# A change to a kernel

A Trainium2 kernel in raw Bass. Each change is traced through the code before it is run; then its result is given, and at the end why.

## The inputs

From the reference program:

~~~python
kernel_name = 'mk_xattn_ffn_d1_seqx_r8_c3f5f6'
~~~

The reference program's inputs, by name, type and shape:

~~~text
x: float32 [4, 512, 128]
ctx_1024: float32 [4, 77, 128]
mask_BxS2_bf0: bool [4, 77]
L0_xattn_Wq: float32 [128, 128]
L0_xattn_bq: float32 [128]
L0_xattn_Wk: float32 [128, 128]
L0_xattn_bk: float32 [128]
L0_xattn_Wv: float32 [128, 128]
L0_xattn_bv: float32 [128]
L0_xattn_Wo: float32 [128, 128]
L0_xattn_bo: float32 [128]
L0_ffn_w_r1: float32 [128, 32]
L0_ffn_b_r1: float32 [32]
L0_ffn_w_r2: float32 [32, 8]
L0_ffn_b_r2: float32 [8]
L0_ffn_w_h1: float32 [128, 32]
L0_ffn_b_h1: float32 [32]
L0_ffn_w_h2: float32 [32, 1]
L0_ffn_b_h2: float32 [1]
L0_ffn_expert_w1: float32 [8, 256, 64]
L0_ffn_expert_b1: float32 [8, 64]
L0_ffn_expert_w2: float32 [8, 64, 384]
L0_ffn_expert_b2: float32 [8, 384]
L0_ffn_w_s1: float32 [256, 64]
L0_ffn_b_s1: float32 [64]
L0_ffn_w_s2: float32 [64, 384]
L0_ffn_b_s2: float32 [384]
L0_ffn_shared_weight: float32 []
L0_ffn_w_f1: float32 [128, 256]
L0_ffn_b_f1: float32 [256]
L0_ffn_w_f2: float32 [256, 128]
L0_ffn_b_f2: float32 [128]
L0_ffn_integration_weight: float32 [128]
L0_ffn_mu: float32 [128]
~~~

## The kernel

This version passes the check below. Parts that the changes do not touch are left out, as marked.

~~~python
from contextlib import ExitStack
import numpy as np
import concourse.bass as bass
from concourse import mybir
F32 = mybir.dt.float32
F32R = mybir.dt.float32r
BF16 = mybir.dt.bfloat16
U32 = mybir.dt.uint32
U8 = mybir.dt.uint8
ACT = mybir.ActivationFunctionType
ALU = mybir.AluOpType
AX_X = mybir.AxisListType.X
P = 128
B, S, D = 4, 512, 128
KL = 77
NH, DH = 16, 8
NG = 4
NS = 4
ROWS = 32
ONE_ROW = 3 * DH
MAX_ROW = ONE_ROW + 1
NT = S // P
E, H = 8, 64
NK = E * H // P
NB = B
ONE_UNIT = H
LAST = 2 * NB - 1
NEG = -float(2 ** 100)
EPS = 1e-5
DT = 0.1
EXP_LN, GELU_TANH, SOFTPLUS = 6, 10, 24
G_BANKS = 3
PT_TILES = 2 * NS
WARM_PRODUCTS = (8, 6)
MASK_ORDER = (("m", 0), ("m", 1), ("h", 0), ("m", 2), ("h", 1), ("l", 0), ("m", 3), ("h", 2), ("l", 1), ("h", 3), ("l", 2), ("l", 3))
POOL_CLEARS = 8
KEYS_CLEARED = 5
C_IDENT, C_EXPERT, C_ONEHOT, C_LO_Q, C_LO_K, C_SPLIT1, C_SPLIT2, C_RANK, C_END = 0, 128, 132, 133, 134, 135, 136, 137, 145
V_B1, V_BS1, V_BF1, V_BF2, V_MU, V_IW, V_BH1, V_BR1, V_END = 0, 4, 5, 7, 8, 9, 10, 11, 16
def shape_constants():
    c = np.zeros((P, C_END), np.float32)
    p = np.arange(P)
    c[:, C_IDENT:C_IDENT + P] = np.eye(P)
    for k in range(NK):
        c[:, C_EXPERT + k] = E - (2 * k + p // H)
    c[:, C_ONEHOT] = np.where(p < 3 * E, E - p % E, -1)
    c[:, C_RANK:C_RANK + E] = E - np.arange(E)
    part = p % ROWS // DH
    c[:, C_LO_Q] = np.where(part == 2, 1, 0)
    c[:, C_LO_K] = np.where(part == 1, 1, 0)
    c[:, C_SPLIT1] = np.where(p >= E, -1, 0)
    c[:, C_SPLIT2] = np.where(p >= 2 * E, -1, 0)
    return c
PLACES = {
# ... lines 55 to 65 left out
SETUP = {
# ... lines 67 to 74 left out
FIRST_FFN = {
# ... lines 76 to 79 left out
STEP = 24
FFN_PLACES = {
# ... lines 82 to 90 left out
TAIL = (("h1", "f1a", "f1b"), ("h2", "f2"))
LAST_FFN = {
# ... lines 93 to 96 left out
ENGINES = ("pe", "act", "dve", "pool")
PAIRED = {"sc": (0, -0.9)}
STAGE_COUNT = {"q": NG, "S": NG * NT, "sc": NH, "exp": NH, "pv": NG, "bc": 4, "kproj": NG, "kput": NG, "warm": 2}
# ... lines 100 to 103 left out
        for stage, (at, pitch) in table.items():
# ... lines 105 to 115 left out
def act_steps(stage, i, k):
    if stage == "tail":
        return len(TAIL[k]) * len(parts(i))
    if stage in ("gt", "halves"):
        return 1 if i < NB else 3 if (stage, i, k) == ("gt", LAST, 2) else 2
    return {"ln1r": 2, "cols": 3, "wka": 3, "vecs": 2, "ctxT": 1, "kput": 2, "kproj": 1, "setup2": 1, "xT": 1, "q": 1, "mT": 1, "exp": 1, "ev": 2, "o2r": 2,
            "x2T": 1, "r1": 1, "lge": 1, "bc": 1, "w1": NK + 1, "sp": 1}.get(stage, 0)
def dve_steps(stage, i, k):
    if stage == "mix":
        return (3, 4, 7)[k] if i < NB else (4, 5, 9 if i < LAST else 12)[k]
    if stage == "fin":
        return len(parts(i))
    if stage == "tail":
        return 2 * len(parts(i))
    if stage == "bc":
        return k % 2
    if stage == "halves":
        return 1 if i < NB else 2
    return {"ln1": 9, "ln1x": 8, "clear": 10, "prep": 7, "kproj": 3, "vproj": 1, "setup2": 13, "q": 1, "S": 1, "norm": 3,
            "o": 10, "o2x": 8, "lg": 12, "lgx": 4, "round": 2, "mask": 3 * NK}.get(stage, 0)
def pool_steps(stage, i, k):
    return {"xbo": 1, "w1split": 2, "lgx": 4, "w2split": 2, "ones": NG, "vput": NG}.get(stage, 0)
def parts(s):
    return [slice(0, S)] if s < 2 * NB - 1 else [slice(0, S // 2), slice(S // 2, S)]
def quarters(part):
    width = (part.stop - part.start) // NT
    return [slice(part.start + width * i, part.start + width * (i + 1)) for i in range(NT)]
def folded(part):
    return slice(part.start // NT, part.stop // NT)
class Done:
    def __init__(self, order, steps, total=0):
        self.before, self.steps = {}, steps
        for stage in order:
            self.before[stage] = total
            total += steps(*stage)
    def __call__(self, stage, b, k=0, i=None):
        return self.before[(stage, b, k)] + (self.steps(stage, b, k) if i is None else i)
def bank_jobs(order):
    jobs, used, turn = {}, [0] * G_BANKS, 0
    for stage, b, k in order:
# ... lines 156 to 161 left out
        elif stage in ("cols", "vecs", "ctxT", "kproj", "vproj", "xT", "q", "mT", "S", "o", "x2T", "r1", "lg", "bc"):
# ... lines 163 to 171 left out
def xattn_moe_kernel(nc, x, ctx, mask, Wq, bq, Wk, bk, Wv, bv, Wo, bo, w_r1, b_r1, w_r2, b_r2, w_h1, b_h1,
# ... lines 173 to 178 left out
    with ExitStack() as stack:
        def sb(name, shape, dt=F32):
            return stack.enter_context(nc.sbuf_tensor(name, shape, dt))
        def sem(name):
            return stack.enter_context(nc.semaphore(name))
        cst = sb("cst", [P, C_END])
        ident = cst[:, C_IDENT:C_IDENT + P]
        ident_bf = sb("ident_bf", [P, P], BF16)
        ones = sb("ones", [P, P])
# ... lines 188 to 195 left out
        taken = sb("taken", [P, 2, S], F32R)
        qs = sb("qs", [P, 2, NG, S], F32R)
        KB = sb("KB", [P, B, NG, NS, KL], F32R)
        VO = sb("VO", [P, 2, NS, NG, 2, ROWS])
# ... lines 200 to 212 left out
        m_tok = sb("m_tok", [P, 2, NT, P])
        mT = sb("mT", [P, 2, S], F32R)
        PT = sb("PT", [P, PT_TILES, S])
# ... lines 216 to 221 left out
        w_r1_sb = sb("w_r1_sb", [P, D // 4])
        w_r2_sb = sb("w_r2_sb", [P, NT, E])
        br2_row = sb("br2_row", [P, E])
        hr = sb("hr", [P, S // NT])
        logits = sb("logits", [P, NT, E])
        mx = sb("mx", [P, 2, NT])
        pick = sb("pick", [P, NT, E])
        rest = sb("rest", [P, NT, E])
        wk = sb("wk", [P, 6, NT])
        idxf = sb("idxf", [P, 2, NT])
        diag_w = sb("diag_w", [P, 2, NT, P])
        diag_i = sb("diag_i", [P, 2, NT, P], BF16)
        vec_rows = sb("vec_rows", [V_END, P])
        cols = sb("cols", [P, V_END])
        half = sb("half", [P, 4])
        bh2 = sb("bh2", [P, 1])
        shw = sb("shw", [P, 3])
        w1_hi = sb("w1_hi", [P, 2, NK + 1, P], F32R)
        w1_lo = sb("w1_lo", [P, 2, NK + 1, P], F32R)
        w2_hi = sb("w2_hi", [P, NK + 1, 3 * D], F32R)
        w2_lo = sb("w2_lo", [P, NK + 1, 3 * D], F32R)
        b2_hi = sb("b2_hi", [3 * E, 3 * D], BF16)
        b2_s = sb("b2_s", [P, 3 * D], BF16)
        wf1_sb = sb("wf1_sb", [P, 2 * D])
        wf2_sb = sb("wf2_sb", [P, 2, D])
        wh1_sb = sb("wh1_sb", [P, D // 4])
        wh2_col = sb("wh2_col", [P, 1])
        wh2_sb = sb("wh2_sb", [P, NT, P])
        xT = sb("xT", [P, NB, S])
        Wb = sb("Wb", [P, 2, NB, S])
        Ib = sb("Ib", [P, 2, NB, S], BF16)
        OH = sb("OH", [P, 2, NB, S], BF16)
        hid = sb("hid", [P, NK + 1, S])
        w2_in = hid[:].rearrange("p j s -> p (j s)")[:, 0:(NK + 1) * 3 * D].rearrange("p (j o) -> p j o", o=3 * D)
        masked = sb("masked", [P, NK, S])
        staged = masked[:].rearrange("p j s -> p (j s)")
        w1_in = staged[:, 0:2 * (NK + 1) * P].rearrange("p (f j n) -> p f j n", f=2, j=NK + 1)
        b2_rep = staged[0:3 * E, 3 * S:3 * S + 3 * D]
        shared_hi = sb("shared_hi", [P, S], F32R)
        keys_split = Wb[:].rearrange("p u b s -> p (u b s)")[:, 0:2 * B * KL].rearrange("p (i b k) -> p i b k", i=2, b=B)
        mask_hi = qs[:].rearrange("p u g s -> p (u g) s")
        mask_lo = KB[:].rearrange("p b g j k -> p (b g j k)")[:, 0:2 * NK * S].rearrange("p (u s) -> p u s", s=S)
        shared_lo = taken[:, 0, :]
        vT = VO[:].rearrange("p u j g h r -> p (u j g h r)").rearrange("p (b n) -> p b n", b=B)
        flat = [t[:].rearrange("p u t d -> p u (t d)") for t in (xn, m_tok)]
        st_b, st_g = [flat[0][:, 0, :], xnT[:, 1, :]], [flat[1][:, u, :] for u in range(2)]
        st_a = [t[:].rearrange("p g j r -> p (g j r)") for t in (WqA, WkA)]
        acc_g, acc_a = oT[:], xnT[:, 0, :]
        nerr, tmp = ctx_tok[:].rearrange("p b d -> p (b d)"), W_att[:].rearrange("p w d -> p (w d)")
        x_lo = mT[:, 1, :]
        v_hi, v_lo = taken[:, 1, :], mT[:, 0, :]
        xnext, hh = PT[:, 2, :], flat[0][:, 1, :]
        fh = diag_w[:].rearrange("p u t d -> p u (t d)")
        th, rf, zf = rden, PT[:, 0, :], PT[:, 1, :]
        bank = [stack.enter_context(nc.psum_tensor(f"bank{i}", [P, 512], F32)) for i in range(8)]
        G = bank[0:3]
        ST = bank[3:6]
        PV = bank[6:8]
        CT = [[bank[3], bank[4], bank[5]], [bank[6], bank[7], bank[2]]]
        const_in, vec_in, attw_in, ctx_in, proj_in, ffnw_in = (
            sem(n) for n in ("const_in", "vec_in", "attw_in", "ctx_in", "proj_in", "ffnw_in"))
        x_in = [sem(f"x_in{b}") for b in range(B)]
        out_done = sem("out_done")
        max_in = sem("max_in")
        act_done, dve_done, pool_done = sem("act_done"), sem("dve_done"), sem("pool_done")
        bank_full = [sem(f"bank_full{i}") for i in range(G_BANKS)]
        scores_full, pv_done, stream_full = sem("scores_full"), sem("pv_done"), sem("stream_full")
        block = stack.enter_context(nc.Block())
        N_VEC, N_ATT, N_CTX, N_PROJ, N_FFN = 9, 5, 1, 5, 25
        def chunks(s):
            return 2 if s < NB else 3
        def chunk_order(s, k):
            return [0, 2, 1] if (s, k) == (LAST, 2) else [0, 1, 2][:chunks(s)] if k < 2 else [1, 2, 0] if s >= NB else [1, 0]
        def chunk_no(s, k, q):
            if k == 2 and q < chunks(s):
                q = chunk_order(s, k).index(q)
            return sum(3 * chunks(i) for i in range(s)) + k * chunks(s) + q
        def read_by(key):
            kind, b, *k = key
            if kind in ("cols", "vecs", "ctxT", "xT", "mT", "x2T", "r1", "bc"):
                return act_done, act_at(*key)
            if kind in ("kproj", "vproj", "q", "S"):
# ... lines 304 to 312 left out
        before = {}
# ... lines 314 to 318 left out
        def await_product(eng, key):
            i, n = jobs[key]
            eng.wait_ge(bank_full[i], n + 1)
            return G[i]
        @block.sync
        def _(sp):
            def load(dst, src, signal):
                with nc.allow_non_contiguous_dma(reason="small parameters"):
                    sp.dma_start(dst, src).then_inc(signal, 16)
            def row(v):
                return v.rearrange("(a n) -> a n", a=1)
            load(x_tok[:, 0], x[0].rearrange("(t p) d -> p t d", p=P), x_in[0])
# ... lines 331 to 334 left out
            load(qk_rows[0:NG], bq.rearrange("(j g d) -> g j d", j=NS, g=NG), attw_in)
            load(qk_rows[NG:2 * NG], bk.rearrange("(j g d) -> g j d", j=NS, g=NG), attw_in)
            load(mask_words[:], row(mask), attw_in)
            load(Wv_sb, Wv, proj_in)
            load(bv_row[:], bv.partition_broadcast(KL), proj_in)
            load(Wo_sb, Wo, proj_in)
            load(bo_row[:], bo.partition_broadcast(P), proj_in)
            load(br2_row[:], b_r2.partition_broadcast(P), proj_in)
            load(x_tok[:, 1], x[1].rearrange("(t p) d -> p t d", p=P), x_in[1])
            sp.wait_ge(pool_done, 4)
            load(vec_rows[V_B1:V_B1 + 4, :], e_b1.rearrange("(k e) h -> k (e h)", e=2), vec_in)
            load(vec_rows[V_BS1:V_BS1 + 1, 0:H], row(b_s1), vec_in)
            load(vec_rows[V_BF1:V_BF1 + 2, :], b_f1.rearrange("(a n) -> a n", a=2), vec_in)
            load(vec_rows[V_BF2:V_BF2 + 1, :], row(b_f2), vec_in)
            load(vec_rows[V_MU:V_MU + 1, :], row(mu), vec_in)
            load(vec_rows[V_IW:V_IW + 1, :], row(iw), vec_in)
            for v, at in ((b_h1, V_BH1), (b_r1, V_BR1)):
                load(vec_rows[at:at + 1, :].rearrange("a (r n) -> a r n", r=NT), row(v).unsqueeze(1).to_broadcast([1, NT, D // 4]), vec_in)
            load(shw[:, 0:1], shared_weight.partition_broadcast(P), vec_in)
            for b in range(2, B):
                load(x_tok[:, b], x[b].rearrange("(t p) d -> p t d", p=P), x_in[b])
            load(w_r1_sb[:], w_r1, ffnw_in)
            for r in range(NT):
                load(w_r2_sb[ROWS * r:ROWS * (r + 1), r], w_r2, ffnw_in)
            for f in range(2):
                load(w1_in[:, f, 0:NK].rearrange("c j (e h) -> c (j e) h", e=2), e_w1.rearrange("e (f c) h -> f c e h", f=2)[f], ffnw_in)
                for r in range(2):
                    load(w1_in[:, f, NK, r * H:(r + 1) * H], w_s1.rearrange("(f c) h -> f c h", f=2)[f], ffnw_in)
            load(w2_in[:, 0:NK], e_w2.rearrange("(k e) h o -> (e h) k o", e=2), ffnw_in)
            load(w2_in[0:H, NK], w_s2, ffnw_in)
            load(w2_in[ONE_UNIT:ONE_UNIT + 1, NK], row(b_s2), ffnw_in)
            for r in range(3):
                load(b2_rep[r * E:(r + 1) * E], e_b2, ffnw_in)
            load(wf1_sb[:], w_f1, ffnw_in)
            load(wf2_sb[:], w_f2.rearrange("(a c) n -> c a n", a=2), ffnw_in)
            load(wh1_sb[:], w_h1, ffnw_in)
            for r in range(NT):
                load(wh2_col[ROWS * r:ROWS * (r + 1)], w_h2, ffnw_in)
            load(bh2[:], b_h2.partition_broadcast(P), ffnw_in)
            for b in range(B):
                sp.wait_ge(act_done, act_at("mT", b))
                for j in range(NS):
                    sp.dma_start(qs[ROWS * j + MAX_ROW:ROWS * j + MAX_ROW + 1, b % 2, :, :].bitcast(F32),
                                 mT[NG * j:NG * (j + 1), b % 2, :].bitcast(F32)).then_inc(max_in, 16)
            for b in range(B):
                cut = parts(NB + b)
                for h, part in enumerate(cut):
                    sp.wait_ge(dve_done, dve_at("fin", NB + b, 0, h + 1))
                    tiles = slice(part.start // P, part.stop // P)
                    sp.dma_start(out[b].rearrange("(t p) d -> p t d", p=P)[:, tiles], x_tok[:, b, tiles]).then_inc(out_done, 16)
            sp.wait_ge(out_done, 16 * sum(len(parts(NB + b)) for b in range(B)))
        @block.gpsimd
        def _(pool):
            n = [0]
            def step(ins):
                ins.then_inc(pool_done, 1)
                n[0] += 1
                if n[0] > 1:
                    pool.wait_ge(pool_done, n[0] - 1)
            def clears():
                tiles = [vec_rows[:], w2_in[:, NK], w_r2_sb[:], wh2_sb[:], KB[:].bitcast(F32), VO[:], m_tok[:], b2_s[:]]
                assert len(tiles) == POOL_CLEARS
                for t in tiles:
                    step(pool.memset(t, 0.0))
                pool.wait_ge(const_in, 16)
                step(pool.tensor_copy(ident_bf[:], ident))
            clears()
            for stage, b, k in order["pool"]:
                if stage == "w1split":
                    pool.wait_ge(ffnw_in, 16 * N_FFN)
                    step(pool.tensor_copy(w1_hi[:], w1_in))
                    pool.wait_ge(pool_done, n[0])
                    step(pool.tensor_tensor(w1_lo[:], w1_in, w1_hi[:].bitcast(F32), ALU.subtract))
                elif stage == "w2split":
                    pool.wait_ge(ffnw_in, 16 * N_FFN)
                    step(pool.tensor_copy(w2_hi[:], w2_in))
                    pool.wait_ge(pool_done, n[0])
                    step(pool.tensor_tensor(w2_lo[:], w2_in, w2_hi[:].bitcast(F32), ALU.subtract))
                elif stage == "ones":
                    pool.wait_ge(pool_done, POOL_CLEARS)
                    for g in range(NG):
                        step(pool.memset(VO[:, :, :, g, 1, DH * g:DH * (g + 1)], 1.0))
                elif stage == "vput":
                    pool.wait_ge(dve_done, dve_at("vproj", 0))
                    if b >= 2:
                        pool.wait_ge(pv_done, NG * (b - 1))
                    for g in range(NG):
                        step(pool.tensor_copy(VO[0:KL, b % 2, :, g, 0, DH * g:DH * (g + 1)],
                                              values[:, b].rearrange("p (j g d) -> p j g d", j=NS, g=NG)[:, :, g, :]))
                elif stage == "xbo":
                    pool.wait_ge(proj_in, 16 * N_PROJ)
                    pool.wait_ge(dve_done, dve_at("ln1x", b))
                    step(pool.tensor_tensor(x_tok[:, b], x_tok[:, b], bo_row[:].unsqueeze(1).to_broadcast([P, NT, D]), ALU.add))
                elif stage == "lgx":
                    pool.wait_ge(dve_done, dve_at("lgx", b))
                    if b > 0:
                        pool.wait_ge(act_done, act_at("bc", b - 1, 3))
                    eye = ident.unsqueeze(1).to_broadcast([P, NT, P])
                    for slot in range(2):
# ... lines 434 to 438 left out
        def _(pe):
            def open_bank(key):
                if key in before:
                    pe.wait_ge(*read_by(before[key]))
                return G[jobs[key][0]]
            def full(key, last):
                last.then_inc(bank_full[jobs[key][0]], 1)
            def ffn_stage(stage, s, k):
                c, second = s % NB, s >= NB
                if stage == "w1":
                    if s == 0:
                        pe.wait_ge(pool_done, pool_at("w1split", 0))
                    pe.wait_ge(dve_done, dve_at("halves", s))
                    for j in range(NK + 1):
# ... lines 453 to 459 left out
                elif stage == "w2":
# ... lines 461 to 467 left out
                    if n >= 2:
                        so, ko = (n - 2) // 3, (n - 2) % 3
                        pe.wait_ge(act_done, act_at("sp", so, ko))
                        pe.wait_ge(act_done, act_at("gt", so, ko))
                    if n == 0:
                        pe.wait_ge(pool_done, pool_at("w2split", 0))
                    if k == 0:
                        pe.wait_ge(dve_done, dve_at("round", s))
                    for q in chunk_order(s, k):
                        t = CT[n % 2][q]
                        o = D * (1, 2, 0)[q]
                        if k > 0:
                            pe.matmul(t[:], lhsT=b2_s[:, o:o + D], rhs=OH[:, k - 1, c, :], start=True, stop=False)
                            units = [(j, mask_hi[:, (k - 1) * NK + j, :], mask_lo[:, (k - 1) * NK + j, :]) for j in range(NK)]
                        else:
                            units = [(NK, shared_hi[:], shared_lo)]
                        first = k > 0 and q == chunk_order(s, k)[0]
                        for j, hi, lo in units:
                            if first:
                                pe.wait_ge(dve_done, dve_at("mask", s, k - 1, MASK_ORDER.index(("h", j)) + 1))
                            pe.matmul(t[:], lhsT=w2_hi[:, j, o:o + D], rhs=hi, start=(k == 0), stop=False)
                            pe.matmul(t[:], lhsT=w2_lo[:, j, o:o + D], rhs=hi, start=False, stop=False)
                        for j, hi, lo in units:
                            if first:
                                pe.wait_ge(dve_done, dve_at("mask", s, k - 1, MASK_ORDER.index(("l", j)) + 1))
                            last = pe.matmul(t[:], lhsT=w2_hi[:, j, o:o + D], rhs=lo, start=False, stop=(j == units[-1][0]))
                        last.then_inc(stream_full, 1)
                elif stage == "tail" and k == 0:
                    for h, part in enumerate(parts(s)):
                        pe.wait_ge(dve_done, dve_at("mix", s, 2) - len(parts(s)) + h + 1)
                        t = open_bank(("h1", s, h))
                        for i, quarter in enumerate(quarters(part)):
                            last = pe.matmul(t[ROWS * i:ROWS * (i + 1), folded(part)], lhsT=wh1_sb[:], rhs=xnext[:, quarter], start=True, stop=True)
                        full(("h1", s, h), last)
                        for name, lhsT in (("f1a", wf1_sb[:, 0:D]), ("f1b", wf1_sb[:, D:2 * D])):
# ... lines 503 to 523 left out
            for stage, b, k in order["pe"]:
# ... lines 525 to 530 left out
                elif stage == "vecs":
                    pe.wait_ge(vec_in, 16 * N_VEC)
                    full((stage, b, k), pe.transpose(t[:, 0:V_END], vec_rows[:], ident[0:V_END, 0:V_END]))
                elif stage == "ctxT":
                    pe.wait_ge(const_in, 16)
                    pe.wait_ge(ctx_in, 16 * N_CTX)
                    for i in range(B):
                        last = pe.transpose(t[:, i * KL:(i + 1) * KL], ctx_tok[0:KL, i, :], ident[0:KL, 0:KL])
# ... lines 539 to 545 left out
                elif stage == "vproj":
                    pe.wait_ge(proj_in, 16 * N_PROJ)
                    for i in range(B):
                        last = pe.matmul(t[0:KL, i * D:(i + 1) * D], lhsT=ctxT[:, i * KL:(i + 1) * KL], rhs=Wv_sb, start=True, stop=True)
# ... lines 550 to 578 left out
                elif stage == "sc":
# ... lines 580 to 584 left out
                    pe.matmul(ST[n % 3][0:KL, :], lhsT=KB[:, b, g, j, :], rhs=qs[:, b % 2, g, :],
                              start=True, stop=True).then_inc(scores_full, 1)
                elif stage == "pv":
                    if k == 0:
                        pe.wait_ge(pool_done, pool_at("vput", b))
                    if b > 0 and k == 0:
                        pe.wait_ge(dve_done, dve_at("norm", b - 1))
# ... lines 592 to 608 left out
                elif stage == "r1":
                    if b == 0:
                        pe.wait_ge(ffnw_in, 16 * N_FFN)
                    pe.wait_ge(act_done, act_at("x2T", b))
                    for i in range(NT):
# ... lines 614 to 618 left out
                elif stage == "bc":
                    pe.wait_ge(pool_done, pool_at("lgx", b, 0, k + 1))
                    if k % 2 == 0:
                        last = pe.matmul(t[:], lhsT=ones[:], rhs=diag_w[:, k // 2], start=True, stop=True)
# ... lines 623 to 628 left out
        def _(act):
            n = [0]
            def step(ins):
                ins.then_inc(act_done, 1)
                n[0] += 1
                if n[0] > 1:
                    act.wait_ge(act_done, n[0] - 1)
            def settle():
                act.wait_ge(act_done, n[0])
            def rstd(r):
                step(act.activation(rs[:, r, 0, :], rs[:, r, 3, :], ACT.Ln))
                settle()
                step(act.activation(rs[:, r, 1, :], rs[:, r, 0, :], ACT.Exp, scale=-0.5))
            loaded = [None]
            def functions(chosen):
                if loaded[0] != chosen:
                    act.add_instruction(mybir.InstLoadActFuncSet(name=nc.get_next_instruction_name(), act_func_set_id=chosen, ins=[], outs=[]))
                    loaded[0] = chosen
# ... lines 647 to 649 left out
            for stage, b, k in order["act"]:
# ... lines 651 to 665 left out
                elif stage == "wka":
                    act.wait_ge(attw_in, 16 * N_ATT)
                    act.wait_ge(dve_done, dve_at("clear", 0, 0, 2))
                    wv = Wk_sb.rearrange("p (j g d) -> p g j d", j=NS, g=NG)
# ... lines 670 to 677 left out
                elif stage in ("kproj", "q"):
                    t = await_product(act, (stage, b, k))
                    act.wait_ge(act_done, act_at("cols", 0))
                    use = splits.index((stage, b, k))
                    if use >= 2:
# ... lines 683 to 687 left out
                elif stage == "kput":
                    act.wait_ge(dve_done, dve_at("kproj", 0, k, 1))
                    act.wait_ge(pool_done, KEYS_CLEARED)
                    for j in (0, 1):
                        r = slice(ROWS * j, ROWS * (j + 1))
# ... lines 693 to 733 left out
                elif stage == "halves":
# ... lines 735 to 738 left out
                    else:
                        await_product(act, ("w1", s - 1, NK))
                    if s >= NB:
                        act.wait_ge(dve_done, dve_at("tail", c, 1))
# ... lines 743 to 745 left out
                elif stage == "w1":
                    s = b
                    if s > 0:
                        act.wait_ge(dve_done, dve_at("mask", s - 1, 1))
                        act.wait_ge(dve_done, dve_at("round", s - 1))
                    else:
                        act.wait_ge(pool_done, pool_at("w2split", 0))
                    for j in range(NK + 1):
                        t = await_product(act, (stage, s, j))
                        rows = slice(0, P if j < NK else H)
                        step(act.activation(hid[rows, j, :], t[rows, :], ACT.Gelu, bias=cols[rows, V_B1 + j:V_B1 + j + 1]))
                elif stage == "tail" and k == 0:
                    s = b
                    if s > 0:
                        await_product(act, ("f2", s - 1, 0))
                    for h, part in enumerate(parts(s)):
                        t = await_product(act, ("h1", s, h))
                        step(act.activation(hh[:, folded(part)], t[:, folded(part)], ACT.Gelu, bias=cols[:, V_BH1:V_BH1 + 1]))
                        for a, name in enumerate(("f1a", "f1b")):
                            t = await_product(act, (name, s, h))
                            step(act.activation(fh[:, a, part], t[:, part], ACT.Gelu, bias=cols[:, V_BF1 + a:V_BF1 + a + 1]))
                elif stage == "tail":
                    s = b
                    if s > 0:
                        act.wait_ge(dve_done, dve_at("tail", s - 1, 1))
                    for h, part in enumerate(parts(s)):
                        t = await_product(act, ("h2", s, h))
                        step(act.activation(th[:, part], t[:, part], ACT.Tanh, bias=half[:, 0:1], scale=0.5))
                        t = await_product(act, ("f2", s, h))
                        step(act.activation(rf[:, part], t[:, part], ACT.Identity, bias=cols[:, V_BF2:V_BF2 + 1]))
                elif stage == "gt":
                    s, u = b, (3 * b + k) % 2
                    if 3 * s + k >= 2:
                        act.wait_ge(dve_done, dve_at("mix", (3 * s + k - 2) // 3, (3 * s + k - 2) % 3))
                    if (s, k) == (LAST, 2):
                        act.wait_ge(stream_full, chunk_no(s, k, 2) + 1)
                        step(act.activation(st_a[u], CT[u][2][:], ACT.Tanh, scale=0.5))
                        act.wait_ge(stream_full, chunk_no(s, k, 1) + 1)
                        for part in parts(s):
                            step(act.activation(st_g[u][:, part], CT[u][1][:, part], ACT.Tanh, scale=0.5))
                        continue
                    act.wait_ge(stream_full, chunk_no(s, k, 1) + 1)
                    step(act.activation(st_g[u], CT[u][1][:], ACT.Tanh, scale=0.5))
                    if s >= NB:
                        act.wait_ge(stream_full, chunk_no(s, k, 2) + 1)
                        step(act.activation(st_a[u], CT[u][2][:], ACT.Tanh, scale=0.5))
                elif stage == "sp":
                    u = (3 * b + k) % 2
                    i = 3 * b + k - 2
                    if i >= 0:
                        act.wait_ge(dve_done, dve_at("mix", i // 3, i % 3))
                    if i == -2:
                        act.wait_ge(bank_full[jobs[("xT", B - 1, 0)][0]], jobs[("xT", B - 1, 0)][1] + 1)
                    act.wait_ge(stream_full, chunk_no(b, k, 0) + 1)
                    step(act.activation(st_b[u], CT[u][0][:], ACT.Softplus))
                if (stage, b, k) in act_at.before:
                    assert n[0] == act_at(stage, b, k), (stage, b, k, n[0], act_at(stage, b, k))
        @block.vector
        def _(dve):
            n = [0]
            def step(ins):
                ins.then_inc(dve_done, 1)
                n[0] += 1
                if n[0] > 1:
                    dve.wait_ge(dve_done, n[0] - 1)
            def settle():
                dve.wait_ge(dve_done, n[0])
            def row_stats(r, src):
                for t in range(NT):
                    step(dve.bn_stats(stats[:, r, t, :], src[:, t, :]))
                settle()
                for t in range(NT):
                    step(dve.bn_aggr(mv[:, r, t, :], stats[:, r, t, :]))
                settle()
                step(dve.tensor_scalar(rs[:, r, 3, :], mv[:, r, :, 1], EPS, None, ALU.add))
# ... lines 821 to 833 left out
            for stage, b, k in order["dve"]:
# ... lines 835 to 852 left out
                elif stage == "prep":
                    dve.wait_ge(attw_in, 16 * N_ATT)
                    settle()
                    step(dve.tensor_scalar(mask_row[:], mask_words[:].bitcast(U8), NEG, None, ALU.mult))
# ... lines 857 to 861 left out
                elif stage in ("kproj", "q"):
# ... lines 863 to 869 left out
                    else:
                        if k >= 2:
                            dve.wait_ge(act_done, act_at("kput", 0, k - 2))
                        step(dve.scalar_tensor_tensor(
                            keys_split[:, k % 2], t[:, 0:B * KL].rearrange("p (b k) -> p b k", b=B), qk_cols[:, 1, k:k + 1],
                            high[:, 0:B * KL].rearrange("p (b k) -> p b k", b=B), ALU.add, ALU.subtract))
                        settle()
                        dve.wait_ge(pool_done, KEYS_CLEARED)
                        for j in (2, 3):
                            r = slice(ROWS * j, ROWS * (j + 1))
                            step(dve.tensor_copy(KB[r, :, k, j, :], keys_split[r, k % 2]))
                elif stage == "vproj":
                    t = await_product(dve, (stage, b, k))
                    step(dve.tensor_tensor(values[:], t[0:KL, :].rearrange("p (b d) -> p b d", b=B), bv_row[:].unsqueeze(1).to_broadcast([KL, B, D]), ALU.add))
                elif stage == "setup2":
                    dve.wait_ge(ffnw_in, 16 * N_FFN)
                    dve.wait_ge(act_done, act_at("setup2", 0))
                    step(dve.tensor_copy(hid[H:P, NK, :], ident[H:P, ONE_UNIT:ONE_UNIT + 1].to_broadcast([P - H, S])))
                    step(dve.tensor_scalar(half[:, 0:1], bh2[:], 0.5, None, ALU.mult))
                    step(dve.tensor_scalar(half[:, 1:2], cols[:, V_IW:V_IW + 1], 0.5, None, ALU.mult))
                    step(dve.reciprocal(half[:, 2:3], shw[:, 2:3]))
                    settle()
                    step(dve.tensor_scalar(half[:, 3:4], half[:, 2:3], -1.0, 1.0, ALU.mult, ALU.add))
                    for i in range(NT):
                        r = slice(ROWS * i, ROWS * (i + 1))
                        step(dve.tensor_copy(wh2_sb[r, i], wh2_col[r].to_broadcast([ROWS, P])))
                    step(dve.tensor_copy(b2_hi[:], b2_rep))
                    settle()
# ... lines 898 to 900 left out
                    settle()
                    step(dve.scalar_tensor_tensor(b2_s[0:3 * E, :], b2_hi[:], cst[0:3 * E, C_SPLIT2:C_SPLIT2 + 1], b2_rep, ALU.mult, ALU.add))
                elif stage == "S":
                    g, i = k // NT, k % NT
                    if b >= 2 and k == 0:
                        await_product(dve, ("mT", b - 2, 0))
                    elif k == 0:
                        dve.wait_ge(pool_done, POOL_CLEARS)
                    t = await_product(dve, (stage, b, k))
                    heads = m_tok[:, b % 2, i, 0:NH].rearrange("p (j g) -> p g j", g=NG)[:, g, :]
# ... lines 911 to 920 left out
                elif stage == "o":
                    t = await_product(dve, (stage, b, k))
                    dve.wait_ge(pool_done, pool_at("xbo", b))
                    step(dve.tensor_tensor(x_tok[:, b].rearrange("p t d -> p (t d)"), t[:], x_tok[:, b].rearrange("p t d -> p (t d)"), ALU.add))
                    settle()
# ... lines 926 to 931 left out
                elif stage == "lg":
# ... lines 933 to 936 left out
                    if b > 0:
                        dve.wait_ge(pool_done, pool_at("lgx", b - 1))
                    rank = cst[:, C_RANK:C_RANK + E].unsqueeze(1).to_broadcast([P, NT, E])
                    def best(slot, of):
                        def each(v):
                            return v.unsqueeze(2).to_broadcast([P, NT, E])
# ... lines 943 to 965 left out
                    settle()
                    step(dve.tensor_tensor(wk[:, 5, :], wk[:, 4, :], wk[:, 1, :], ALU.mult))
                elif stage == "bc" and k % 2:
                    dve.wait_ge(act_done, act_at("bc", b, k))
                    step(dve.tensor_scalar(OH[:, k // 2, b, :], Ib[:, k // 2, b, :], cst[:, C_ONEHOT:C_ONEHOT + 1], None, ALU.is_equal))
                elif stage == "round":
                    if b > 0:
                        dve.wait_ge(stream_full, chunk_no(b - 1, 1, 0))
                    dve.wait_ge(act_done, act_at("w1", b))
                    step(dve.tensor_copy(shared_hi[:], hid[:, NK, :]))
                    settle()
                    step(dve.tensor_tensor(shared_lo, hid[:, NK, :], shared_hi[:].bitcast(F32), ALU.subtract))
                elif stage == "halves":
                    dve.wait_ge(act_done, act_at("halves", b))
                    step(dve.tensor_tensor(x_lo, xT[:, b % NB, :], x_hi[:].bitcast(F32), ALU.subtract))
                    if b >= NB:
                        step(dve.tensor_tensor(v_lo, vT[:, b % NB, :], v_hi.bitcast(F32), ALU.subtract))
                elif stage == "mask":
                    s, c = b, b % NB
                    if s > 0:
                        dve.wait_ge(stream_full, chunk_no(s - 1, k + 1, chunks(s - 1)))
                    else:
                        dve.wait_ge(scores_full, B * NH)
                    for what, j in MASK_ORDER:
                        u = k * NK + j
                        if what == "m":
                            if k == 0:
# ... lines 993 to 999 left out
                elif stage == "mix":
# ... lines 1001 to 1005 left out
                    if k == 0:
                        dve.wait_ge(act_done, act_at("sp", s, k))
                        step(dve.tensor_scalar(nerr, xT[:, c, :], -1.0, cols[:, V_MU:V_MU + 1], ALU.mult, ALU.add))
                        dve.wait_ge(act_done, act_at("gt", s, k))
# ... lines 1010 to 1018 left out
                    elif not second:
                        dve.wait_ge(act_done, act_at("sp", s, k))
                        step(dve.tensor_tensor(beta, beta, w, ALU.mult))
                        settle()
# ... lines 1023 to 1034 left out
                    elif (s, k) == (LAST, 2):
                        v, known = vT[:, c, :], acc_a
                        dve.wait_ge(act_done, act_at("sp", s, k))
                        step(dve.scalar_tensor_tensor(beta, beta, 2.0, nerr, ALU.mult, ALU.mult))
                        dve.wait_ge(act_done, act_at("gt", s, k, 1))
# ... lines 1040 to 1057 left out
                    else:
                        dve.wait_ge(act_done, act_at("sp", s, k))
                        dve.wait_ge(act_done, act_at("gt", s, k))
                        step(dve.scalar_tensor_tensor(gate, gate, 1.0, w, ALU.add, ALU.mult))
# ... lines 1062 to 1092 left out
INPUTS = ["x", "ctx_1024", "mask_BxS2_bf0", "L0_xattn_Wq", "L0_xattn_bq", "L0_xattn_Wk", "L0_xattn_bk", "L0_xattn_Wv",
# ... lines 1094 to 1098 left out
def kernel(**inputs):
# ... lines 1100 to 1103 left out
    for name in INPUTS + ["shape_constants"]:
# ... lines 1105 to 1110 left out
        args.append(nc.dram_tensor(f"in_{name}_dram", a.shape, mybir.dt.from_np(a.dtype), kind="ExternalInput").ap())
    args.append(nc.dram_tensor("out_0_dram", (B, S, D), F32, kind="ExternalOutput").ap())
# ... lines 1113 to 1116 left out
~~~

## The check

Each version is built for the chip and then run in the instruction-level simulator with its race detector on. The run must end, and the outputs must be finite and agree with the reference within bounds. A version can fail by a data race, a semaphore race, a deadlock, NaN or inf, wrong values, a read of memory that it has not written, or a refusal by the build. The simulator fills memory that was never written with NaN and refuses most reads of bytes that still belong to an earlier tile.

## Change 1, to the kernel above

~~~diff
--- before.py
+++ after.py
@@ -23,7 +23,6 @@
 E, H = 8, 64
 NK = E * H // P
 NB = B
-ONE_UNIT = H
 LAST = 2 * NB - 1
 NEG = -float(2 ** 100)
 EPS = 1e-5
@@ -33,10 +32,10 @@
 PT_TILES = 2 * NS
 WARM_PRODUCTS = (8, 6)
 MASK_ORDER = (("m", 0), ("m", 1), ("h", 0), ("m", 2), ("h", 1), ("l", 0), ("m", 3), ("h", 2), ("l", 1), ("h", 3), ("l", 2), ("l", 3))
-POOL_CLEARS = 8
-KEYS_CLEARED = 5
+POOL_CLEARS = 7
+KEYS_CLEARED = 4
 C_IDENT, C_EXPERT, C_ONEHOT, C_LO_Q, C_LO_K, C_SPLIT1, C_SPLIT2, C_RANK, C_END = 0, 128, 132, 133, 134, 135, 136, 137, 145
-V_B1, V_BS1, V_BF1, V_BF2, V_MU, V_IW, V_BH1, V_BR1, V_END = 0, 4, 5, 7, 8, 9, 10, 11, 16
+V_B1, V_BS1, V_BF1, V_BF2, V_MU, V_IW, V_BH1, V_BR1, V_BS2, V_END = 0, 4, 5, 7, 8, 9, 10, 11, 12, 16
 def shape_constants():
     c = np.zeros((P, C_END), np.float32)
     p = np.arange(P)
@@ -134,7 +133,7 @@
     return {"ln1": 9, "ln1x": 8, "clear": 10, "prep": 7, "kproj": 3, "vproj": 1, "setup2": 13, "q": 1, "S": 1, "norm": 3,
             "o": 10, "o2x": 8, "lg": 12, "lgx": 4, "round": 2, "mask": 3 * NK}.get(stage, 0)
 def pool_steps(stage, i, k):
-    return {"xbo": 1, "w1split": 2, "lgx": 4, "w2split": 2, "ones": NG, "vput": NG}.get(stage, 0)
+    return {"xbo": 1, "w1split": 2, "lgx": 4, "w2split": 3, "ones": NG, "vput": NG}.get(stage, 0)
 def parts(s):
     return [slice(0, S)] if s < 2 * NB - 1 else [slice(0, S // 2), slice(S // 2, S)]
 def quarters(part):
@@ -234,6 +233,7 @@
         vec_rows = sb("vec_rows", [V_END, P])
         cols = sb("cols", [P, V_END])
         half = sb("half", [P, 4])
+        half_s2 = sb("half_s2", [P, 3])
         bh2 = sb("bh2", [P, 1])
         shw = sb("shw", [P, 3])
         w1_hi = sb("w1_hi", [P, 2, NK + 1, P], F32R)
@@ -257,11 +257,10 @@
         staged = masked[:].rearrange("p j s -> p (j s)")
         w1_in = staged[:, 0:2 * (NK + 1) * P].rearrange("p (f j n) -> p f j n", f=2, j=NK + 1)
         b2_rep = staged[0:3 * E, 3 * S:3 * S + 3 * D]
-        shared_hi = sb("shared_hi", [P, S], F32R)
+        shared = sb("shared", [P, S], F32R)
         keys_split = Wb[:].rearrange("p u b s -> p (u b s)")[:, 0:2 * B * KL].rearrange("p (i b k) -> p i b k", i=2, b=B)
         mask_hi = qs[:].rearrange("p u g s -> p (u g) s")
         mask_lo = KB[:].rearrange("p b g j k -> p (b g j k)")[:, 0:2 * NK * S].rearrange("p (u s) -> p u s", s=S)
-        shared_lo = taken[:, 0, :]
         vT = VO[:].rearrange("p u j g h r -> p (u j g h r)").rearrange("p (b n) -> p b n", b=B)
         flat = [t[:].rearrange("p u t d -> p u (t d)") for t in (xn, m_tok)]
         st_b, st_g = [flat[0][:, 0, :], xnT[:, 1, :]], [flat[1][:, u, :] for u in range(2)]
@@ -287,7 +286,7 @@
         bank_full = [sem(f"bank_full{i}") for i in range(G_BANKS)]
         scores_full, pv_done, stream_full = sem("scores_full"), sem("pv_done"), sem("stream_full")
         block = stack.enter_context(nc.Block())
-        N_VEC, N_ATT, N_CTX, N_PROJ, N_FFN = 9, 5, 1, 5, 25
+        N_VEC, N_ATT, N_CTX, N_PROJ, N_FFN = 10, 5, 1, 5, 25
         def chunks(s):
             return 2 if s < NB else 3
         def chunk_order(s, k):
@@ -341,9 +340,10 @@
             load(bo_row[:], bo.partition_broadcast(P), proj_in)
             load(br2_row[:], b_r2.partition_broadcast(P), proj_in)
             load(x_tok[:, 1], x[1].rearrange("(t p) d -> p t d", p=P), x_in[1])
-            sp.wait_ge(pool_done, 4)
+            sp.wait_ge(pool_done, 3)
             load(vec_rows[V_B1:V_B1 + 4, :], e_b1.rearrange("(k e) h -> k (e h)", e=2), vec_in)
-            load(vec_rows[V_BS1:V_BS1 + 1, 0:H], row(b_s1), vec_in)
+            load(vec_rows[V_BS1:V_BS1 + 1, :].rearrange("a (r n) -> a r n", r=2), row(b_s1).unsqueeze(1).to_broadcast([1, 2, H]), vec_in)
+            load(vec_rows[V_BS2:V_BS2 + 3, :], b_s2.rearrange("(a n) -> a n", a=3), vec_in)
             load(vec_rows[V_BF1:V_BF1 + 2, :], b_f1.rearrange("(a n) -> a n", a=2), vec_in)
             load(vec_rows[V_BF2:V_BF2 + 1, :], row(b_f2), vec_in)
             load(vec_rows[V_MU:V_MU + 1, :], row(mu), vec_in)
@@ -361,8 +361,8 @@
                 for r in range(2):
                     load(w1_in[:, f, NK, r * H:(r + 1) * H], w_s1.rearrange("(f c) h -> f c h", f=2)[f], ffnw_in)
             load(w2_in[:, 0:NK], e_w2.rearrange("(k e) h o -> (e h) k o", e=2), ffnw_in)
-            load(w2_in[0:H, NK], w_s2, ffnw_in)
-            load(w2_in[ONE_UNIT:ONE_UNIT + 1, NK], row(b_s2), ffnw_in)
+            for r in range(2):
+                load(w2_in[r * H:(r + 1) * H, NK], w_s2, ffnw_in)
             for r in range(3):
                 load(b2_rep[r * E:(r + 1) * E], e_b2, ffnw_in)
             load(wf1_sb[:], w_f1, ffnw_in)
@@ -392,7 +392,7 @@
                 if n[0] > 1:
                     pool.wait_ge(pool_done, n[0] - 1)
             def clears():
-                tiles = [vec_rows[:], w2_in[:, NK], w_r2_sb[:], wh2_sb[:], KB[:].bitcast(F32), VO[:], m_tok[:], b2_s[:]]
+                tiles = [vec_rows[:], w_r2_sb[:], wh2_sb[:], KB[:].bitcast(F32), VO[:], m_tok[:], b2_s[:]]
                 assert len(tiles) == POOL_CLEARS
                 for t in tiles:
                     step(pool.memset(t, 0.0))
@@ -410,6 +410,9 @@
                     step(pool.tensor_copy(w2_hi[:], w2_in))
                     pool.wait_ge(pool_done, n[0])
                     step(pool.tensor_tensor(w2_lo[:], w2_in, w2_hi[:].bitcast(F32), ALU.subtract))
+                    pool.wait_ge(pool_done, n[0])
+                    step(pool.tensor_tensor(w2_lo[H:P, NK], w2_lo[H:P, NK].bitcast(F32), w2_lo[H:P, NK].bitcast(F32), ALU.subtract))
+                    pool.wait_ge(pool_done, n[0])
                 elif stage == "ones":
                     pool.wait_ge(pool_done, POOL_CLEARS)
                     for g in range(NG):
@@ -480,12 +483,14 @@
                             pe.matmul(t[:], lhsT=b2_s[:, o:o + D], rhs=OH[:, k - 1, c, :], start=True, stop=False)
                             units = [(j, mask_hi[:, (k - 1) * NK + j, :], mask_lo[:, (k - 1) * NK + j, :]) for j in range(NK)]
                         else:
-                            units = [(NK, shared_hi[:], shared_lo)]
+                            units = []
+                            pe.matmul(t[:], lhsT=w2_lo[:, NK, o:o + D], rhs=shared[:], start=True, stop=False)
+                            last = pe.matmul(t[:], lhsT=w2_hi[:, NK, o:o + D], rhs=shared[:], start=False, stop=True)
                         first = k > 0 and q == chunk_order(s, k)[0]
                         for j, hi, lo in units:
                             if first:
                                 pe.wait_ge(dve_done, dve_at("mask", s, k - 1, MASK_ORDER.index(("h", j)) + 1))
-                            pe.matmul(t[:], lhsT=w2_hi[:, j, o:o + D], rhs=hi, start=(k == 0), stop=False)
+                            pe.matmul(t[:], lhsT=w2_hi[:, j, o:o + D], rhs=hi, start=False, stop=False)
                             pe.matmul(t[:], lhsT=w2_lo[:, j, o:o + D], rhs=hi, start=False, stop=False)
                         for j, hi, lo in units:
                             if first:
@@ -752,8 +757,7 @@
                         act.wait_ge(pool_done, pool_at("w2split", 0))
                     for j in range(NK + 1):
                         t = await_product(act, (stage, s, j))
-                        rows = slice(0, P if j < NK else H)
-                        step(act.activation(hid[rows, j, :], t[rows, :], ACT.Gelu, bias=cols[rows, V_B1 + j:V_B1 + j + 1]))
+                        step(act.activation(hid[:, j, :], t[:], ACT.Gelu, bias=cols[:, V_B1 + j:V_B1 + j + 1]))
                 elif stage == "tail" and k == 0:
                     s = b
                     if s > 0:
@@ -785,10 +789,10 @@
                             step(act.activation(st_g[u][:, part], CT[u][1][:, part], ACT.Tanh, scale=0.5))
                         continue
                     act.wait_ge(stream_full, chunk_no(s, k, 1) + 1)
-                    step(act.activation(st_g[u], CT[u][1][:], ACT.Tanh, scale=0.5))
+                    step(act.activation(st_g[u], CT[u][1][:], ACT.Tanh, bias=half_s2[:, 2:3] if k == 0 else 0.0, scale=0.5))
                     if s >= NB:
                         act.wait_ge(stream_full, chunk_no(s, k, 2) + 1)
-                        step(act.activation(st_a[u], CT[u][2][:], ACT.Tanh, scale=0.5))
+                        step(act.activation(st_a[u], CT[u][2][:], ACT.Tanh, bias=half_s2[:, 0:1] if k == 0 else 0.0, scale=0.5))
                 elif stage == "sp":
                     u = (3 * b + k) % 2
                     i = 3 * b + k - 2
@@ -797,7 +801,7 @@
                     if i == -2:
                         act.wait_ge(bank_full[jobs[("xT", B - 1, 0)][0]], jobs[("xT", B - 1, 0)][1] + 1)
                     act.wait_ge(stream_full, chunk_no(b, k, 0) + 1)
-                    step(act.activation(st_b[u], CT[u][0][:], ACT.Softplus))
+                    step(act.activation(st_b[u], CT[u][0][:], ACT.Softplus, bias=cols[:, V_BS2 + 1:V_BS2 + 2] if k == 0 else 0.0))
                 if (stage, b, k) in act_at.before:
                     assert n[0] == act_at(stage, b, k), (stage, b, k, n[0], act_at(stage, b, k))
         @block.vector
@@ -884,7 +888,7 @@
                 elif stage == "setup2":
                     dve.wait_ge(ffnw_in, 16 * N_FFN)
                     dve.wait_ge(act_done, act_at("setup2", 0))
-                    step(dve.tensor_copy(hid[H:P, NK, :], ident[H:P, ONE_UNIT:ONE_UNIT + 1].to_broadcast([P - H, S])))
+                    step(dve.tensor_scalar(half_s2[:], cols[:, V_BS2:V_BS2 + 3], 0.5, None, ALU.mult))
                     step(dve.tensor_scalar(half[:, 0:1], bh2[:], 0.5, None, ALU.mult))
                     step(dve.tensor_scalar(half[:, 1:2], cols[:, V_IW:V_IW + 1], 0.5, None, ALU.mult))
                     step(dve.reciprocal(half[:, 2:3], shw[:, 2:3]))
@@ -972,9 +976,9 @@
                     if b > 0:
                         dve.wait_ge(stream_full, chunk_no(b - 1, 1, 0))
                     dve.wait_ge(act_done, act_at("w1", b))
-                    step(dve.tensor_copy(shared_hi[:], hid[:, NK, :]))
-                    settle()
-                    step(dve.tensor_tensor(shared_lo, hid[:, NK, :], shared_hi[:].bitcast(F32), ALU.subtract))
+                    step(dve.tensor_copy(shared[:], hid[:, NK, :]))
+                    settle()
+                    step(dve.tensor_tensor(shared[H:P, :], hid[H:P, NK, :], shared[H:P, :].bitcast(F32), ALU.subtract))
                 elif stage == "halves":
                     dve.wait_ge(act_done, act_at("halves", b))
                     step(dve.tensor_tensor(x_lo, xT[:, b % NB, :], x_hi[:].bitcast(F32), ALU.subtract))
~~~

### Trace

1. Hunks in order.
- `ONE_UNIT` goes.
- `POOL_CLEARS` 8→7, `KEYS_CLEARED` 5→4, new row index `V_BS2 = 12`.
- `pool_steps` for `w2split` 2→3.
- New SBUF tile `half_s2 [P, 3]`. `shared_hi` becomes `shared`, and the `shared_lo` view of `taken[:, 0, :]` goes.
- `N_VEC` 9→10.
- SP waits `pool_done` 3 instead of 4, loads `b_s1` into both halves of its row, and loads `b_s2` into rows 12 to 14.
- `w_s2` goes into both halves of `w2_in[:, NK]`, and the `b_s2` row load there goes.
- `clears` drops `w2_in[:, NK]`.
- Pool gets a third `w2split` instruction, on `w2_lo[H:P, NK]`.
- PE at `k == 0` issues two products per chunk instead of three.
- ACT `w1` covers 128 rows for `j = NK`; `gt` and `sp` take a bias at `k == 0`.
- DVE `setup2` writes `half_s2` instead of ones in `hid`; `round` builds both parts in `shared`.

2. Pool counts. The clears are now `vec_rows`, `w_r2_sb`, `wh2_sb`, `KB`, `VO`, `m_tok`, `b2_s`: seven, as the assert demands. `KB` is the fourth, so `KEYS_CLEARED = 4` covers it. SP's old value of 4 covered `vec_rows`, `w2_in`, `w_r2_sb` and `wh2_sb`; 3 covers the remaining three. The offset passed as `total` when `pool_at` is made is in left-out lines. The visible default is 0, so something is passed there, but whether it is written with `POOL_CLEARS` cannot be read.

3. Does the `pool_done` count inside `w2split` stay consistent? Three `step` calls are made and `pool_steps` returns 3. `wait_ge(pool_done, n[0])` stands before the second and third instructions and after the third. Every wait is on increments already issued, so none can hang. `pool_at("w2split", 0)` covers the third write, and both PE at `n == 0` and ACT `w1` at `s == 0` wait for it.

4. DMA counts. `vec_in` now has b1, bs1, bs2, bf1, bf2, mu, iw, bh1, br1 and shw: 10, equal to `N_VEC`. For `ffnw_in` two loads (`w_s2`, `b_s2`) become two loads (`r` = 0, 1), so 25 stands. Had either been one off, the wait would hang or pass early; neither is.

5. Do the new `vec_rows` rows collide? Used rows are 0–3, 4, 5–6, 7, 8, 9, 10, 11 and now 12–14; `V_END` is 16. `b_s2` was loaded as one row of 3·128 = 384, so `(a n) -> a n` with a = 3 gives [3, 128]. The `b_s1` destination is [1, 2, 64] and its source is broadcast to [1, 2, 64]. The memset of `vec_rows` is first in the clears, and SP waits for 3. The transpose takes `vec_rows[:]` into `t[:, 0:V_END]`, so columns 12–14 come out. ACT's copy to `cols` is left out; `V_END` is unchanged and the product spans all 16 columns.

6. Is `w2_in[:, NK]` fully written without its memset? Rows 0–63 and 64–127 are both loaded with the [64, 384] `w_s2`. `w2_in[:, 0:NK]` is loaded whole. So `tensor_copy(w2_hi[:], w2_in)` meets no unwritten byte. No memset now precedes the DMA on those bytes, so no write pair needs ordering there.

7. Pool's third instruction: `w2_lo[H:P, NK]` minus itself, in place. The operands are SBUF, start at partition 64, shape [64, 384]. The values are finite (a rounding residue), so the result is 0. Each Q7 core touches only its own partitions, and the wait on the second instruction is there. The output keeps the F32R type, as the second instruction's did.

8. Does the arithmetic agree? `shared[0:64]` holds hi(h) and `shared[64:128]` holds h − hi(h), given that both halves of `hid[:, NK]` carry the same h. `w2_hi` holds hi(w) in both halves; `w2_lo` holds lo(w) above and 0 below. The first product is lo(w)·hi(h) + 0; the second is hi(w)·hi(h) + hi(w)·lo(h). These are the old three terms, without the bias that the one-unit used to carry.

9. Are both halves of `hid` really h? `w_s1` is loaded for `r` in 0, 1 into columns 0–63 and 64–127 of `w1_in[:, f, NK]`. ACT now reads `t[:]` for `j = NK`, which needs 128 output rows from PE. That matmul's `lhsT` slice is in left-out lines. The duplicated columns and the 128-wide tile fit a full-width product, but the printed lines do not prove it. The bias column `V_B1 + 4` is `V_BS1`, now duplicated in both halves.

10. `round`: the `tensor_copy` writes 128 rows, `settle()` waits for it, then the subtract reads `hid[H:P]` and `shared[H:P]` and writes `shared[H:P]`. Both SBUF inputs start at partition 64, so the different-quadrant hang in the Trainium skill's VectorE page does not apply. The read and write are the same address elementwise, with no shifted overlap. PE reads `shared` only after `dve_at("round", s)`, both steps. Overwriting: `round(b)` waits `chunk_no(b - 1, 1, 0)`, for b = 1 equal to 2, the number of `k = 0` chunks of pass 0; for b = 5, 4·6 + 3 = 27, again all `k = 0` chunks of pass 4. Ordered.

11. ACT's wider write to `hid[:, NK]`. For s > 0 it waits `dve_at("round", s - 1)`, which read all rows. For s = 0, `hid[:, 4]` is elements 2048–2559, while `w2_in` ends at 5·384 = 1920. The DVE ones-write on rows 64–127 is gone, so nothing else touches them. `round` waits `act_at("w1", b)`.

12. PE group. At `k == 0` the lo product has `start=True`, the hi product `start=False, stop=True`. `units = []`, so both loops and `units[-1]` are skipped, and `last` is the hi product, which increments `stream_full`. For k > 0, the `b2_s` product starts the group, so `start=False` equals the old `k == 0` value. The wait on `sp` and `gt` two chunks groups back still precedes.

13. Do the biases match the chunks? `o = D * (1, 2, 0)[q]`: q = 0 takes outputs 128–255, `sp` uses `V_BS2 + 1`; q = 1 takes 256–383, `gt` uses `half_s2[:, 2:3]`; q = 2 takes 0–127, `half_s2[:, 0:1]`. Output features lie on partitions, so a [P, 1] bias fits. Tanh of 0.5·x + 0.5·b needs the halved bias, Softplus the whole one. The `LAST, 2` branch has k = 2 and needs none. The `bias=0.0` immediate is what the Trainium skill's ScalarE page allows for the operand.

14. Who orders `half_s2` before ACT's first `gt`? ACT waits `stream_full`, which PE posts after waiting for `round` on DVE. `setup2` must stand before `round` in DVE's order; `engine_order` is left out, but the old `hid` ones were read by the first `round`, so the old kernel was right only with that order. `setup2` keeps 13 steps, one for one, and its wait on `act_at("setup2", 0)` already precedes a `cols` read. `half_s2` is never rewritten.

15. Space grows by a 12-byte row, before padding. `taken[:, 0, :]` merely loses users.

16. Weighing: counts, ordering, operand quadrants and arithmetic all hold in the printed lines. The riskiest access is ACT's read of PSUM rows 64–127 for `j = NK`, resting on the duplicated `w_s1` columns; the riskiest ordering, `half_s2`, is closed by `pe.wait_ge(dve_done, dve_at("round", s))`. The forecast is a pass.

Verdict before the run: it passes the check (chance of passing: 88 in 100).

### Result

The version passed the check.

## Why change 1 passed

A near version failed with a data race:

~~~text
RaceCondition: Serialization hazard (Pool instruction with Q7 core 0 reading SBUF partitions 64-79 then Pool instruction with Q7 core 4 reading SBUF partitions 64-79): the earlier instruction is Pool instruction #27 and engine Pool is only synchronized with Pool instructions through #26 when the current instruction issues; two Q7 cores both reading, or both writing, the same 16 SBUF partitions at the same time can corrupt data and hang the Pool engine (seen on trn2 hardware). Make the Pool engine wait for the earlier instruction's completion before it issues the current one.
Earlier instruction:
[cut]
~~~

From that version to this one:

~~~diff
--- before.py
+++ after.py
@@ -413,4 +413,5 @@
                     pool.wait_ge(pool_done, n[0])
                     step(pool.tensor_tensor(w2_lo[H:P, NK], w2_lo[H:P, NK].bitcast(F32), w2_lo[H:P, NK].bitcast(F32), ALU.subtract))
+                    pool.wait_ge(pool_done, n[0])
                 elif stage == "ones":
                     pool.wait_ge(pool_done, POOL_CLEARS)
~~~

The weakest place is the third `w2split` instruction on Pool. Its operands are `w2_lo[H:P, NK]`, which start at partition 64. By the message, Q7 core 0 serves partitions 64-79 in that instruction, while in an instruction starting at partition 0 core 4 serves them.

`step` waits only for `n[0] - 1`, so after this instruction Pool knows only that the one before it is done. The line that keeps it right is the last `pool.wait_ge(pool_done, n[0])`, which holds the next Pool instruction until the subtract is complete. The wait before the subtract does the same against the full-width instruction that writes `w2_lo`.

The near version differs in that one line. Its message names instruction #27 with core 0 reading 64-79, then a Pool instruction with core 4 reading 64-79, with Pool synchronized only through #26. That is the `n[0] - 1` wait of `step`. #27 is the subtract, the only instruction that the added wait newly covers; which Pool instruction follows comes from the left-out order.

The rule comes from the message, which reports the hazard as seen on trn2. The Trainium skill's GPSIMD page adds that consecutive Pool instructions are no barrier between the cores. Pool instructions printed before the change start at partition 0, so each core kept its partitions; part of `lgx` is left out.

The trace in hindsight. The forecast was right, but the deciding line was not seen for what it does. Step 3 reads the wait after the third instruction only as a count that cannot hang.

Step 7 is false in "Each Q7 core touches only its own partitions": with a start at partition 64, core 0 reads 64-79, which core 4 serves in full-width instructions. Step 16 therefore ranks the PSUM rows and `half_s2` as riskiest and leaves the Pool overlap out.

Steps 2, 5, 9 and 14 leaned on left-out lines. For the simulator, the pass settles their doubts about the `pool_at` offset, the `cols` copy, the 128-row product and the place of `setup2`.

To carry over. When a Pool compute instruction is added on a partition slice that does not start at 0, check that a wait or an explicit drain makes Pool see full completion between it and each neighbouring Pool instruction in which a different Q7 core reads, or writes, the same 16 partitions as it does; for such a pair a helper that waits for all but the latest instruction is not enough.
